# Ternary octonion feed-forward with guarded lag attention on normalised rows

A Trainium2 kernel in raw Bass, and a series of changes to it. Each change is traced through the code, then its result is given.

One list, `units`, is walked by TensorE, ScalarE and VectorE in the same order, and each engine serves a unit in the iteration of its place or in later ones; ScalarE's loop runs to `N + 8`, the other two to `N + 2`. Unit n works in the PSUM bank pair `n % 4` of `acc`, where TensorE writes the products, ScalarE copies quarters out and VectorE adds and subtracts them, mostly in place. The `"T"` units turn staged weights into ternary slots in `wg`, `wu` and `wd`; the `"X"`, `"G"`, `"U"` and `"N"` units carry each group of 256 rows through the feed-forward. GpSimd computes the reciprocal deviations and the low halves of the hidden tiles of all but the last `"U"` unit, and the sync and ScalarE queues issue the loads. Every order across engines, and most orders within one engine, are stated by explicit semaphore counts.

## The inputs

The reference program's inputs, by name, type and shape:

~~~text
L0_attn_x: float32 [1, 2048, 1024]
L0_ffn_w_gate: float32 [8, 341, 128]
L0_ffn_w_up: float32 [8, 341, 128]
L0_ffn_w_down: float32 [8, 128, 341]
~~~

## The kernel

This version passes the check below. Parts that the changes do not touch are left out, as marked.

~~~python
def octonion_ffn_attention_kernel(nc, x, w_gate, w_up, w_down, dft, lag, out):
    import concourse.bass as bass
    from concourse import mybir
    from contextlib import ExitStack
    F32, F16, I32 = mybir.dt.float32, mybir.dt.float16, mybir.dt.int32
    ALU, ACT, AX = mybir.AluOpType, mybir.ActivationFunctionType, mybir.AxisListType
    P = 128
    ROWS, D = x.shape
    NJ, HB, DB = w_gate.shape
    NC = 3
    CH = -(-HB // NC)
    WIDE = tuple(len(range(c, HB, NC)) for c in range(NC))
    T = 256
    NT = T // P
    G = ROWS // T
    NTILE = ROWS // P
    N_W = NJ * HB * DB
    EPS = 1e-5
    XS = 512.0
    HS = 2.0 ** -7
    POWER = 1.0 / 4096.0
    MARGIN = 112.0
    LAG_SCALE = 16.0
    NL = lag.shape[2]
    NQ = dft.shape[1]
    TOP = 6
    STEPS = 35
    UP_SPECTRAL = (((0, 0, 10), (0, 11, 12), (1, 1, 13), (1, 10, 11), (2, 4, 8), (2, 15, 14), (3, 5, 15), (3, 14, 9)),
                   ((0, 6, 12), (0, 7, 8), (1, 12, 13), (1, 13, 9), (2, 2, 14), (2, 3, 10), (3, 8, 15), (3, 9, 11)))
    UP_TERMS = (((0, 18, 1), (0, 19, 5), (1, 20, 3), (1, 23, 6), (2, 16, 2), (2, 21, 4), (3, 17, 7), (3, 22, 0)),
                ((0, 19, 1), (0, 20, 6), (1, 18, 4), (1, 23, 2), (2, 21, 0), (2, 22, 5), (3, 16, 7), (3, 17, 3)))
    DOWN_SPECTRAL = (((0, 2, 9), (0, 9, 13), (1, 3, 12), (1, 8, 8), (2, 6, 11), (2, 13, 15), (3, 7, 14), (3, 12, 10)),
                     ((0, 0, 15), (0, 11, 8), (1, 1, 9), (1, 10, 14), (2, 4, 13), (2, 15, 10), (3, 5, 11), (3, 14, 12)))
    DOWN_TERMS = (((0, 20, 2), (0, 23, 7), (1, 16, 1), (1, 17, 5), (2, 18, 3), (2, 21, 4), (3, 19, 6), (3, 22, 0)),
                  ((0, 21, 2), (0, 24, 4), (1, 19, 0), (1, 20, 7), (2, 22, 5), (2, 23, 1), (3, 18, 6), (3, 25, 3)))
    UP_EIGHTS = ((16, 0, 1, 1), (17, 1, 3, -1), (20, 4, 2, 1), (22, 6, 2, -1))
    DOWN_EIGHTS = ((16, 0, 4, 1), (20, 4, 2, -1), (22, 6, 2, 1), (24, 0, 2, -1))
    NS, NSD = 24, 26
# ... lines 39 to 55 left out
    N = len(units)
    place = {u: n for n, u in enumerate(units)}
    def rank(kinds):
        return {u: i for i, u in enumerate(u for u in units if u[0] in kinds)}
# ... lines 60 to 63 left out
    LAST = len(u_no) - 1
    halves, free_after = {}, {}
    spare = [(i, None) for i in range(8)]
    for u in units:
# ... lines 68 to 71 left out
            free_after[u[1:3]] = [n for _, n in two if n]
        if u[0] == "N":
            spare += [(halves[u[1], c][u[2]], u) for c in range(NC)]
    sum_at, var_at, rstd_at, norm_at, dot_at = {}, {}, {}, {}, {}
    for g in range(2, G):
        a, b = g - 2, g - 1
        sum_at[place["U", a, 2, 0]], sum_at[place["G", a, 2, 1]] = (g, 0), (g, 1)
        var_at[place["U", a, 2, 1]], var_at[place["F", b]] = (g, 0), (g, 1)
        rstd_at[u_no["U", a, 2, 1]] = g
        norm_at[place["G", b, 0, 1]], norm_at[place["U", b, 0, 1]] = (g, 0), (g, 1)
        dot_at[place["N", b - 1, 0]], dot_at[place["X", g, 0]] = (g, 0), (g, 1)
    dot_at[place["T", 1, 0]], dot_at[place["S", 1]] = (0, 0), (0, 1)
    sum_at[place["U", 0, 0, 1]], sum_at[place["T", 0, 1]] = (1, 0), (1, 1)
    var_at[place["T", 1, 1]], var_at[place["F", 0]] = (1, 0), (1, 1)
    rstd_at[2] = 1
    norm_at[place["U", 0, 1, 1]], norm_at[place["T", 0, 2]] = (1, 0), (1, 1)
    dot_at[place["X", 1, 0]], dot_at[place["S", 2]] = (1, 0), (1, 1)
    bound_at = place["N", G - 2, 1]
    ctx = ExitStack()
    with ctx:
        def sb(name, shape, dt):
            return ctx.enter_context(nc.sbuf_tensor(name, shape, dt))
        def sem(name):
            return ctx.enter_context(nc.semaphore(name))
        wg = sb("wg", [P, NC, NS, P], F16)
        wu = sb("wu", [P, NC, NS, P], F16)
        wd = sb("wd", [CH, NSD, NC, DB], F16)
        xop = sb("xop", [P, 2, 2 * NJ, 2, T], F16)
        hop = sb("hop", [P, 8, 2 * NJ, 2, P], F16)
        hx = sb("hx", [P, 4, 4, T], F32)
# ... lines 102 to 144 left out
        slow_xx = slow[:, 4 * D:6 * D]
        slow_acc = slow[:, 6 * D:7 * D]
        slow_junk = slow[:, 7 * D:8 * D]
        slow_mask = slow[:, 8 * D:9 * D]
        slow_top = slow[:, 9 * D:9 * D + 8]
        slow_neg = slow[:, 9 * D + 8:9 * D + 9]
        slow_st = slow[:, 9 * D + 16:9 * D + 32]
        acc = ctx.enter_context(nc.psum_tensor("acc", [P, 4, 2, 512], F32))
        def bank_pair(n, rows=P):
            return acc[0:rows, n % 4, :, :]
        x_in = [sem(f"x_in{t}") for t in range(NT)]; zx_in = [sem(f"zx_in{t}") for t in range(NT)]
        w_in = [sem(f"w_in{m}") for m in range(3)]; tab_in = sem("tab_in"); out_st = sem("out_st")
        const_done = sem("const_done"); pchain = sem("pchain"); zeroed = sem("zeroed"); row_zero = sem("row_zero"); padded = sem("padded"); table_in = sem("table_in")
        abs_done = [sem(f"abs_done{m}") for m in range(3)]
        total_mm = sem("total_mm"); total_read = sem("total_read"); thr_done = [sem(f"thr_done{m}") for m in range(3)]
        wt_mm = sem("wt_mm"); sign_done = sem("sign_done"); tern_done = sem("tern_done"); pairs_done = sem("pairs_done")
        slots_done = sem("slots_done"); eights_done = sem("eights_done"); scales_done = sem("scales_done")
        x_mm = sem("x_mm"); spec_mm = sem("spec_mm"); term_mm = sem("term_mm"); dft_mm = sem("dft_mm"); lag_mm = sem("lag_mm"); flag_mm = sem("flag_mm")
        copied = sem("copied"); l1_done = sem("l1_done"); y_done = sem("y_done")
        xhi_done = sem("xhi_done"); xhs_done = sem("xhs_done"); xlo_done = sem("xlo_done"); x_ready = sem("x_ready"); fold_done = sem("fold_done")
        silu_done = sem("silu_done"); h_done = sem("h_done"); hhi_done = sem("hhi_done"); h_free = sem("h_free")
        hpair_done = sem("hpair_done"); hs_done = sem("hs_done"); hhs_done = sem("hhs_done"); h_ready = sem("h_ready")
        sum_done = sem("sum_done"); mean_done = sem("mean_done"); var_done = sem("var_done");
        newton = sem("newton"); ln_done = sem("ln_done"); norm_done = sem("norm_done"); dot_done = sem("dot_done")
        power_done = sem("power_done"); bound_done = sem("bound_done"); z_done = sem("z_done"); tail_pair = sem("tail_pair"); tail_sum = sem("tail_sum"); tail_ready = sem("tail_ready"); out_done = sem("out_done")
        chain = sem("chain"); flag_sum = sem("flag_sum"); flag_done = sem("flag_done"); dve_tick = sem("dve_tick")
        s_sem = {n: sem("slow_" + n) for n in ("x_in", "ex_in", "dve", "act", "st", "ob")}
        s_lag = sem("slow_lag"); s_add = sem("slow_add")
        x_rows = x.rearrange("(n p) d -> n p d", p=P)
        out_rows = out.rearrange("(n p) d -> n p d", p=P)
        block = ctx.enter_context(nc.Block())
        def half_of(c_halves, first, level):
            a, b = c_halves
            return hop[0:CH, a:b + 1:b - a, first:first + 4, level, :]
        def by_tile(a):
            return a.rearrange("p i (b t) -> p b i t", t=P)
        @block.sync
        def _(sp):
            for t in range(NT):
                sp.dma_start(xr[:, t, :], x_rows[t, :, :]).then_inc(x_in[t], 16)
            for lo, hi in ((0, 96), (96, 112), (112, 113)):
                if lo == 96:
                    sp.wait_ge(row_zero, 2)
                sp.dma_start(stage[1][lo:hi, :].rearrange("p (j e) -> p j e", j=NJ),
                             w_up[:, NC * lo:NC * hi, :].rearrange("j (p c) d -> p j (c d)", c=NC)).then_inc(w_in[1], 16)
            sp.dma_start(stage[1][113:114, :].rearrange("p (j e) -> p j e", j=NJ)[:, :, 0:2 * DB],
                         w_up[:, NC * 113:HB, :].rearrange("j (p c) d -> p j (c d)", c=2)).then_inc(w_in[1], 16)
            sp.dma_start(down_stage, w_down.rearrange("j o h -> o j h")).then_inc(w_in[2], 16)
            sp.dma_start(dft_sb[:, :, :], dft).then_inc(tab_in, 16)
            sp.dma_start(lag_sb[:, :, :], lag).then_inc(tab_in, 16)
            def load_x(g):
                sp.wait_ge(x_mm, x_no["X", g - 1, 1] + 1)
                sp.wait_ge(dot_done, NT * g)
                for t in range(NT):
                    sp.dma_start(xr[:, t, :], x_rows[NT * g + t, :, :]).then_inc(x_in[t], 16)
            load_x(1)
            load_x(2)
            sp.wait_ge(slots_done, len(t_no))
            sp.wait_ge(eights_done, len(t_no))
            for t in range(NT):
                sp.dma_start(zx[:, t, :], x_rows[t, :, :]).then_inc(zx_in[t], 16)
            for g in range(G):
                for t in range(NT):
                    k = NT * g + t
                    sp.wait_ge(out_done, k + 1)
                    sp.dma_start(out_rows[k, :, :], zx[:, t, :]).then_inc(out_st, 16)
                    if g < G - 1:
                        sp.wait_ge(out_st, 16 * (k + 1))
                        sp.dma_start(zx[:, t, :], x_rows[k + NT, :, :]).then_inc(zx_in[t], 16)
                    if t == 0 and g + 3 < G:
                        load_x(g + 3)
            sp.wait_ge(out_st, 16 * NTILE)
            sp.nop()
        @block.tensor
        def _(pe):
            pe.wait_ge(const_done, 2)
            def bank_free(u):
                kind = u[0]
# ... lines 223 to 228 left out
                elif kind == "X":
                    pe.wait_ge(x_ready, x_no[u] + 1)
                elif kind == "F":
                    pe.wait_ge(bound_done, f_no[u] + 1)
# ... lines 233 to 273 left out
            for n in range(N + 2):
                if n < N:
# ... lines 276 to 279 left out
                    if kind in "GU":
# ... lines 281 to 283 left out
                        if u == ("G", 0, 0, 0):
                            pe.wait_ge(padded, 2)
                        if kind == "G" and u[2:] == (0, 0):
                            pe.wait_ge(x_ready, 2 * u[1] + 2)
# ... lines 288 to 301 left out
                    elif kind == "F":
                        if u[1] == 0:
                            pe.wait_ge(tab_in, 32)
                        pe.wait_ge(fold_done, u[1] + 1)
                        pe.wait_ge(xhs_done, x_no["X", u[1], 0] + 1)
                        for m in range(NQ):
                            for q in range(NQ):
# ... lines 309 to 312 left out
                    elif kind == "T":
                        _, m, c = u
                        if c == 0:
                            pe.wait_ge(w_in[m], 64 if m < 2 else 16)
                        for j in range(NJ):
                            if m < 2:
# ... lines 319 to 324 left out
                    elif kind == "S":
                        pe.wait_ge(abs_done[u[1]], 2 if u[1] == 0 else 1)
                        nc.tensor.matmul(acc[:, n % 4, 0, 0:2], ones[:, :], asum[:, u[1], :], start=True, stop=True).then_inc(total_mm, 1)
                    elif kind == "R":
                        pe.wait_ge(flag_sum, 1)
                        nc.tensor.matmul(acc[:, n % 4, 0, 0:1], ones[:, :], fs[:, :], start=True, stop=True).then_inc(flag_mm, 1)
                if n >= 2:
                    u = units[n - 2]
# ... lines 333 to 342 left out
                                last = nc.tensor.matmul(acc[:, (n - 2) % 4, 1, NL * t:NL * (t + 1)], pw[:, m, P * t:P * (t + 1)], lag_sb[:, m, :],
                                                        start=t == 0 and m == 0, stop=t == NT - 1 and m == NQ - 1)
                        last.then_inc(lag_mm, 1)
        @block.scalar
        def _(act):
            for lo, hi in ((0, 96), (96, 112), (112, 113)):
                if lo == 96:
                    act.wait_ge(row_zero, 1)
                act.dma_start(stage[0][lo:hi, :].rearrange("p (j e) -> p j e", j=NJ),
                              w_gate[:, NC * lo:NC * hi, :].rearrange("j (p c) d -> p j (c d)", c=NC)).then_inc(w_in[0], 16)
            act.dma_start(stage[0][113:114, :].rearrange("p (j e) -> p j e", j=NJ)[:, :, 0:2 * DB],
                          w_gate[:, NC * 113:HB, :].rearrange("j (p c) d -> p j (c d)", c=2)).then_inc(w_in[0], 16)
            act.wait_ge(const_done, 2)
            nc.scalar.activation(junk[:, 0:1], ones[:, 0:1], ACT.Silu).then_inc(table_in, 1)
            act.wait_ge(table_in, 1)
            def row_sum(g, t):
                k = NT * g + t
                act.wait_ge(x_in[t], 16 * (g + 1))
                if k:
                    act.wait_ge(sum_done, k)
                if g:
                    act.wait_ge(var_done, NT * g)
                nc.scalar.activation(junk[:, :], xr[:, t, :], ACT.Copy, accum_out=sm[:, k:k + 1]).then_inc(sum_done, 1)
                if t == NT - 1:
                    act.wait_ge(sum_done, k + 1)
                    nc.scalar.activation(nm[:, NT * g:NT * g + NT], sm[:, NT * g:NT * g + NT], ACT.Copy, scale=-1.0 / D).then_inc(mean_done, 1)
            def row_var(g, t):
                k = NT * g + t
                act.wait_ge(mean_done, g + 1)
                act.wait_ge(sum_done, NT * g + NT)
                if k:
                    act.wait_ge(var_done, k)
                nc.scalar.activation(junk[:, :], xr[:, t, :], ACT.Square, bias=nm[:, k:k + 1], accum_out=vr[:, k:k + 1]).then_inc(var_done, 1)
            def normalise(g, t):
                k = NT * g + t
                act.wait_ge(ln_done, g + 1)
                nc.scalar.activation(xr[:, t, :], xr[:, t, :], ACT.Identity, bias=nmrs[:, k:k + 1], scale=rs[:, k:k + 1]).then_inc(norm_done, 1)
            def absolute(m):
                act.wait_ge(w_in[m], 64 if m < 2 else 16)
                act.wait_ge(zeroed, 1)
                whole = NJ * NC * DB
                if m == 0:
                    nc.scalar.activation(abs_junk[0:CH, whole // 2:whole], stage[0][0:CH, whole // 2:whole], ACT.Abs, accum_out=asum[0:CH, 0, 1:2]).then_inc(abs_done[0], 1)
                elif m == 1:
                    act.wait_ge(abs_done[0], 2)
                    nc.scalar.activation(abs_junk[0:CH, 0:whole], stage[1][0:CH, :], ACT.Abs, accum_out=asum[0:CH, 1, 0:1]).then_inc(abs_done[1], 1)
                else:
                    act.wait_ge(abs_done[1], 1)
                    nc.scalar.activation(abs_junk[:, 0:NJ * HB], stage[2], ACT.Abs, accum_out=asum[:, 2, 0:1]).then_inc(abs_done[2], 1)
            def signs(n, u):
                _, m, c = u
                k = t_no[u]
                rows, cols = (P, WIDE[c]) if m < 2 else (WIDE[c], DB)
                act.wait_ge(wt_mm, k + 1)
                act.wait_ge(thr_done[m], 1)
                if k >= 2:
                    act.wait_ge(pairs_done, k - 1)
                    act.wait_ge(eights_done, k - 1)
                for b in range(2):
                    nc.scalar.activation(wt[k % 2][0:rows, 4 * b:4 * b + 4, 0:cols],
                                         acc[0:rows, n % 4, b, :].rearrange("p (j d) -> p j d", j=4)[:, :, 0:cols],
                                         ACT.Sign, bias=thr[0:rows, m:m + 1]).then_inc(sign_done, 1)
            def eights(u):
                _, m, c = u
                k = t_no[u]
                act.wait_ge(tern_done, 2 * k + 2)
                for slot, j, count, sign in UP_EIGHTS if m < 2 else DOWN_EIGHTS:
                    if m < 2:
                        dst = (wg, wu)[m][:, c, slot:slot + count, 0:WIDE[c]]
                        src = wt[k % 2][:, j:j + count, 0:WIDE[c]]
                    else:
                        dst = wd[0:WIDE[c], slot:slot + count, c, :]
                        src = wt[k % 2][0:WIDE[c], j:j + count, :]
                    last = nc.scalar.activation(dst, src, ACT.Copy, scale=8.0 * sign)
                last.then_inc(eights_done, 1)
            for n in range(N + 8):
# ... lines 419 to 437 left out
                if n < N:
# ... lines 439 to 447 left out
                    if kind in "GUNX":
# ... lines 449 to 452 left out
                        if kind == "X":
                            act.wait_ge(x_mm, x_no[u] + 1)
                            nc.scalar.activation(pk[:, q % 2, :, :], pair[:, :, T:2 * T], ACT.Copy, scale=XS).then_inc(copied, 1)
                            nc.scalar.activation(xop[:, u[1] % 2, 4 * u[2]:4 * u[2] + 4, 0, :], pair.rearrange("p b (i t) -> p (b i) t", t=T),
                                                 ACT.Copy, scale=XS).then_inc(xhi_done, 1)
                        else:
                            act.wait_ge(spec_mm, prod_no[u] + 1)
                            if kind == "N":
                                nc.scalar.activation(pk[:, q % 2, :, :].rearrange("p y (i t) -> p y i t", t=P),
                                                     pair.rearrange("p y (s t) -> p y s t", t=P)[:, :, 1::2, :], ACT.Copy).then_inc(copied, 1)
                            else:
                                nc.scalar.activation(pk[0:CH, q % 2, :, :], pair[0:CH, :, T:2 * T], ACT.Copy).then_inc(copied, 1)
                    if kind == "F":
                        act.wait_ge(dft_mm, f_no[u] + 1)
                        nc.scalar.activation(pw[:, :, :].rearrange("p m t -> p (m t)"), acc[:, n % 4, 0, :], ACT.Square, scale=POWER).then_inc(power_done, 1)
                    if u == ("T", 1, 0):
                        absolute(1)
                    if u == ("G", 0, 0, 0):
                        absolute(2)
                if 2 <= n < N + 2 and units[n - 2][0] == "G":
                    u = units[n - 2]
                    m = g_no[u]
                    pair = bank_pair(n - 2, CH)
                    act.wait_ge(term_mm, prod_no[u] + 1)
                    if m >= 4:
                        act.wait_ge(h_free, m - 3)
                    if m == 0:
                        act.wait_ge(scales_done, 1)
                        act.wait_ge(abs_done[2], 1)
                    four = pair.rearrange("p b (i t) -> p (b i) t", t=T)
                    if u[3] == 0:
                        nc.scalar.activation(hx[0:CH, m % 4, 0:3, :], four[:, 0:3, :], ACT.Silu, scale=gsc[0:CH, :])
                        nc.scalar.activation(hx[0:CH, m % 4, 3, :], four[:, 3, :], ACT.Silu, scale=ngsc[0:CH, :]).then_inc(silu_done, 1)
                    else:
                        nc.scalar.activation(hx[0:CH, m % 4, :, :], four, ACT.Silu, scale=gsc[0:CH, :]).then_inc(silu_done, 1)
                if 1 <= n <= N:
                    u = units[n - 1]
                    if u[0] == "X":
                        act.wait_ge(y_done, 4 * quad_no[u] + 4)
                        nc.scalar.activation(xop[:, u[1] % 2, NJ + 4 * u[2]:NJ + 4 * u[2] + 4, 0, :],
                                             bank_pair(n - 1).rearrange("p b (i t) -> p (b i) t", t=T), ACT.Copy).then_inc(xhs_done, 1)
                    if u[0] == "T":
                        signs(n - 1, u)
                        eights(u)
                    if u[0] == "N":
                        _, g, t = u
                        k = NT * g + t
                        act.wait_ge(zx_in[t], 16 * (g + 1))
                        nc.scalar.activation(zx[:, t, :], zx[:, t, :], ACT.Identity, bias=nmrs[:, k:k + 1], scale=onep[:, k:k + 1]).then_inc(z_done, 1)
                if n in sum_at:
                    row_sum(*sum_at[n])
                if n in var_at:
                    row_var(*var_at[n])
                if n in norm_at:
                    normalise(*norm_at[n])
            act.wait_ge(flag_done, 1)
# ... lines 509 to 522 left out
        def _(dve):
            count = [0]
            def link(ins):
                count[0] += 1
                ins.then_inc(chain, 1)
                dve.wait_ge(chain, count[0])
            nc.vector.memset(asum[:, :, :], 0.0).then_inc(zeroed, 1)
            for wm in (wg, wu):
                nc.vector.memset(wm[:, :, :, WIDE[2]:P], 0.0).then_inc(padded, 1)
            dve.wait_ge(padded, 2)
            dve.wait_ge(zeroed, 1)
            def thresholds(n, m):
                dve.wait_ge(total_mm, m + 1)
                nc.vector.tensor_reduce(tot[:, m:m + 1], acc[:, n % 4, 0, 0:2], AX.X, ALU.add).then_inc(total_read, 1)
                dve.wait_ge(total_read, m + 1)
                nc.vector.tensor_scalar_mul(thr[:, m:m + 1], tot[:, m:m + 1], 0.5 / N_W).then_inc(thr_done[m], 1)
                dve.wait_ge(thr_done[m], 1)
            def up_scales():
                nc.vector.tensor_scalar_mul(gsc[:, :], thr[:, 0:1], 0.5 / XS)
                nc.vector.tensor_scalar_mul(ngsc[:, :], thr[:, 0:1], -0.5 / XS)
                link(nc.vector.reciprocal(hsc[:, :], thr[:, 0:1]))
                link(nc.vector.tensor_scalar_mul(nhsc[:, :], hsc[:, :], -HS / (8.0 * XS)))
                nc.vector.tensor_scalar_mul(hsc[:, :], hsc[:, :], HS / (8.0 * XS)).then_inc(scales_done, 1)
                dve.wait_ge(scales_done, 1)
            def out_scales():
                link(nc.vector.tensor_scalar(osc[:, :], thr[:, 0:1], thr[:, 1:2], 2.0 / HS, ALU.mult, ALU.mult))
                link(nc.vector.tensor_tensor(osc[:, :], osc[:, :], thr[:, 2:3], ALU.mult))
                link(nc.vector.tensor_scalar_mul(nosc[:, :], osc[:, :], -1.0))
            def weight_slots(n, u):
# ... lines 552 to 565 left out
                nc.vector.tensor_tensor(s[:, 0:3:2, :, :], two[:, :, 0, :, :], two[:, :, 1, :, :], ALU.add)
                nc.vector.tensor_tensor(s[:, 1:4:2, :, :], two[:, :, 0, :, :], two[:, :, 1, :, :], ALU.subtract).then_inc(pairs_done, 1)
                dve.wait_ge(pairs_done, k + 1)
                for op, (a, alu) in enumerate(((0, ALU.add), (0, ALU.subtract), (1, ALU.add), (1, ALU.subtract))):
# ... lines 570 to 575 left out
            def dot(g, t):
                k = NT * g + t
                dve.wait_ge(norm_done, NT * g + NT)
                if k:
                    dve.wait_ge(dot_done, k)
                nc.vector.scalar_tensor_tensor(dj[:, :], xr[:, t, 0:D // 2], 1.0, xr[:, t, D // 2:D], ALU.mult, ALU.mult,
                                               accum_out=dots[:, k:k + 1]).then_inc(dot_done, 1)
            def bound():
                dve.wait_ge(bound_done, G)
                dve.wait_ge(ln_done, G)
                dve.wait_ge(dot_done, NTILE)
                link(nc.vector.tensor_tensor(hb[:, :], rs[:, :], rs[:, :], ALU.mult))
                link(nc.vector.tensor_scalar(hb[:, :], hb[:, :], -LAG_SCALE * D * EPS, LAG_SCALE * D, ALU.mult, ALU.add))
                link(nc.vector.scalar_tensor_tensor(hb[:, :], dots[:, :], -2.0 * LAG_SCALE, hb[:, :], ALU.mult, ALU.add))
                link(nc.vector.tensor_tensor(hb[:, :], hb[:, :], dmin[:, :], ALU.min))
                link(nc.vector.tensor_scalar(hb[:, :], hb[:, :], MARGIN * LAG_SCALE, None, ALU.is_lt))
                nc.vector.tensor_reduce(fs[:, :], hb[:, :], AX.X, ALU.add).then_inc(flag_sum, 1)
# ... lines 593 to 603 left out
                    room = [bd[0:rows, q % 2, i, :] for i in range(2)]
                return four, odd, room
            def first_adds(n, u):
                kind, q = u[0], quad_no[u]
                (p0, p1, p2, _), (o1, o3), (b, d) = quad_parts(n, u)
                if kind == "X" and u[2] == 1:
                    b, d = d, b
                dve.wait_ge(copied, q + 1)
                if q >= 2:
                    dve.wait_ge(y_done, 4 * q - 4)
                if kind == "X":
                    nc.vector.scalar_tensor_tensor(b, p2, XS, o3, ALU.mult, ALU.add).then_inc(l1_done, 1)
                    dve.wait_ge(xlo_done, x_no[u] + 1)
                    nc.vector.scalar_tensor_tensor(p1, p0, XS, o1, ALU.mult, ALU.subtract).then_inc(l1_done, 1)
                    nc.vector.scalar_tensor_tensor(d, p2, XS, o3, ALU.mult, ALU.subtract).then_inc(l1_done, 1)
                    dve.wait_ge(l1_done, 4 * q + 2)
                    nc.vector.scalar_tensor_tensor(p0, p0, XS, o1, ALU.mult, ALU.add).then_inc(l1_done, 1)
                else:
                    nc.vector.tensor_tensor(b, p2, o3, ALU.add).then_inc(l1_done, 1)
                    nc.vector.tensor_tensor(p1, p0, o1, ALU.subtract).then_inc(l1_done, 1)
                    nc.vector.tensor_tensor(d, p2, o3, ALU.subtract).then_inc(l1_done, 1)
                    dve.wait_ge(l1_done, 4 * q + 2)
                    nc.vector.tensor_tensor(p0, p0, o1, ALU.add).then_inc(l1_done, 1)
            def second_adds(n, u):
                kind, q = u[0], quad_no[u]
                (p0, p1, p2, p3), _, (b, d) = quad_parts(n, u)
                dve.wait_ge(l1_done, 4 * q + 3)
                if kind == "X" and u[2] == 1:
                    if u[1] > 0:
                        dve.wait_ge(dft_mm, u[1])
                    nc.vector.tensor_tensor(fold1[:, :], p1, b, ALU.add).then_inc(fold_done, 1)
                if kind == "N":
                    nc.vector.tensor_tensor(p3, p1, d, ALU.subtract).then_inc(y_done, 1)
                    dve.wait_ge(l1_done, 4 * q + 4)
                    nc.vector.tensor_tensor(p2, p0, b, ALU.subtract).then_inc(y_done, 1)
                    dve.wait_ge(y_done, 4 * q + 1)
                    nc.vector.tensor_tensor(p1, p1, d, ALU.add).then_inc(y_done, 1)
                    dve.wait_ge(y_done, 4 * q + 2)
                    nc.vector.tensor_tensor(p0, p0, b, ALU.add).then_inc(y_done, 1)
                elif kind == "X":
                    nc.vector.scalar_tensor_tensor(p3, p1, -1.0, d, ALU.mult, ALU.add).then_inc(y_done, 1)
                    dve.wait_ge(l1_done, 4 * q + 4)
                    nc.vector.scalar_tensor_tensor(p2, p0, -1.0, b, ALU.mult, ALU.add).then_inc(y_done, 1)
                    dve.wait_ge(y_done, 4 * q + 1)
                    if u[2] == 1:
                        dve.wait_ge(fold_done, u[1] + 1)
                    nc.vector.tensor_tensor(p1, p1, d, ALU.add).then_inc(y_done, 1)
                    dve.wait_ge(y_done, 4 * q + 2)
                    nc.vector.tensor_tensor(p0, p0, b, ALU.add).then_inc(y_done, 1)
                elif u[3] == 0:
                    nc.vector.scalar_tensor_tensor(p3, p1, -1.0, d, ALU.mult, ALU.subtract).then_inc(y_done, 1)
                    dve.wait_ge(l1_done, 4 * q + 4)
                    nc.vector.scalar_tensor_tensor(p2, p0, -1.0, b, ALU.mult, ALU.subtract).then_inc(y_done, 1)
                    dve.wait_ge(y_done, 4 * q + 1)
                    nc.vector.scalar_tensor_tensor(p1, p1, -1.0, d, ALU.mult, ALU.add).then_inc(y_done, 1)
                    dve.wait_ge(y_done, 4 * q + 2)
                    nc.vector.scalar_tensor_tensor(p0, p0, -1.0, b, ALU.mult, ALU.add).then_inc(y_done, 1)
                else:
                    nc.vector.tensor_tensor(p3, p1, d, ALU.add).then_inc(y_done, 1)
                    dve.wait_ge(l1_done, 4 * q + 4)
                    nc.vector.tensor_tensor(p2, p0, b, ALU.add).then_inc(y_done, 1)
                    dve.wait_ge(y_done, 4 * q + 1)
                    nc.vector.tensor_tensor(p1, p1, d, ALU.subtract).then_inc(y_done, 1)
                    dve.wait_ge(y_done, 4 * q + 2)
                    nc.vector.tensor_tensor(p0, p0, b, ALU.subtract).then_inc(y_done, 1)
            def split_last(v):
                _, g, c, Y = v
# ... lines 671 to 675 left out
                nc.vector.tensor_tensor(four[:, 0:3:2, :], h[:, 0:4:2, :], h[:, 1:4:2, :], ALU.add)
                nc.vector.tensor_tensor(four[:, 1:4:2, :], h[:, 0:4:2, :], h[:, 1:4:2, :], ALU.subtract).then_inc(tail_pair, 1)
                dve.wait_ge(tail_pair, 1)
                nc.vector.tensor_tensor(sums[:, 0:2, :], four[:, 0:2, :], four[:, 2:4, :], ALU.add)
                nc.vector.tensor_tensor(sums[:, 2:4, :], four[:, 0:2, :], four[:, 2:4, :], ALU.subtract).then_inc(tail_sum, 1)
                dve.wait_ge(hhi_done, LAST + 1)
                nc.vector.tensor_tensor(half_of(halves[g, c], 4 * Y, 1), by_tile(h), half_of(halves[g, c], 4 * Y, 0), ALU.subtract)
                dve.wait_ge(hhs_done, LAST + 1)
                dve.wait_ge(tail_sum, 1)
                nc.vector.tensor_tensor(half_of(halves[g, c], NJ + 4 * Y, 1), by_tile(sums), half_of(halves[g, c], NJ + 4 * Y, 0), ALU.subtract).then_inc(tail_ready, 1)
                dve.wait_ge(tail_ready, 1)
            for n in range(N + 2):
                u = units[n] if n < N else ("",)
                kind = u[0]
                if kind == "X":
                    four = bank_pair(n).rearrange("p b (i t) -> p (b i) t", t=T)
                    at = 4 * u[2]
                    dve.wait_ge(xhi_done, x_no[u] + 1)
                    nc.vector.scalar_tensor_tensor(xop[:, u[1] % 2, at:at + 4, 1, :], four, XS, xop[:, u[1] % 2, at:at + 4, 0, :], ALU.mult, ALU.subtract).then_inc(xlo_done, 1)
                if u == ("T", 0, 0):
                    dve.wait_ge(w_in[0], 64)
                    half = NJ * NC * DB // 2
                    nc.vector.tensor_reduce(asum[0:CH, 0, 0:1], stage[0][0:CH, 0:half], AX.X, ALU.add, apply_absolute_value=True).then_inc(abs_done[0], 1)
                    dve.wait_ge(ln_done, 1)
                    nc.vector.tensor_scalar(xr[:, 1, :], xr[:, 1, :], nm[:, 1:2], rs[:, 1:2], ALU.add, ALU.mult).then_inc(norm_done, 1)
                if kind and kind in "GUNX":
                    first_adds(n, u)
                if n >= 2:
                    v = units[n - 2]
                    if v[0] == "U":
                        m = u_no[v]
                        dve.wait_ge(term_mm, prod_no[v] + 1)
                        dve.wait_ge(silu_done, m + 1)
                        nc.vector.scalar_tensor_tensor(hx[0:CH, m % 4, :, :], hx[0:CH, m % 4, :, :], (hsc, nhsc)[v[3]][0:CH, :],
                                                       bank_pair(n - 2, CH).rearrange("p b (i t) -> p (b i) t", t=T), ALU.mult, ALU.mult).then_inc(h_done, 1)
                        if m == LAST:
                            split_last(v)
# ... lines 713 to 717 left out
                        dve.wait_ge(z_done, n_no[v] + 1)
                        nc.vector.scalar_tensor_tensor(res[:, 0, :, :], pair[:, 0, :, :], osc[:, :], res[:, 0, :, :], ALU.mult, ALU.add)
                        nc.vector.scalar_tensor_tensor(res[:, 1, 0:3, :], pair[:, 1, 0:3, :], osc[:, :], res[:, 1, 0:3, :], ALU.mult, ALU.add)
                        nc.vector.scalar_tensor_tensor(res[:, 1, 3, :], pair[:, 1, 3, :], nosc[:, :], res[:, 1, 3, :], ALU.mult, ALU.add).then_inc(out_done, 1)
                    elif v[0] == "F":
                        dve.wait_ge(lag_mm, f_no[v] + 1)
                        nc.vector.tensor_reduce(dmin[:, NT * v[1]:NT * v[1] + NT], acc[:, (n - 2) % 4, 1, :].rearrange("p (t l) -> p t l", t=NT),
                                                AX.X, ALU.min).then_inc(bound_done, 1)
                if kind and kind in "GUNX":
                    second_adds(n, u)
                if kind == "S":
                    thresholds(n, u[1])
                    if u[1] == 0:
                        up_scales()
                    if u[1] == 2:
                        out_scales()
                if kind == "R":
                    dve.wait_ge(flag_mm, 1)
                    nc.vector.tensor_copy(flag[:, :], acc[:, n % 4, 0, 0:1]).then_inc(flag_done, 1)
                if 1 <= n <= N:
                    v = units[n - 1]
                    if v[0] == "X":
                        at = NJ + 4 * v[2]
                        dve.wait_ge(xhs_done, x_no[v] + 1)
                        nc.vector.tensor_tensor(xop[:, v[1] % 2, at:at + 4, 1, :], bank_pair(n - 1).rearrange("p b (i t) -> p (b i) t", t=T),
                                                xop[:, v[1] % 2, at:at + 4, 0, :], ALU.subtract).then_inc(x_ready, 1)
                    if v[0] == "T":
                        weight_slots(n - 1, v)
# ... lines 746 to 754 left out
                    def then(ins):
                        step[0] += 1
                        ins.then_inc(s_sem["dve"], 1)
                        dve.wait_ge(s_sem["dve"], STEPS * n + step[0])
                        dve.sem_inc(dve_tick, 1)
# ... lines 760 to 805 left out
        def _(pool):
            for m in range(2):
                nc.gpsimd.memset(up_stage[m][96:CH, :, 2, :], 0.0).then_inc(row_zero, 1)
                pool.wait_ge(row_zero, m + 1)
            nc.gpsimd.memset(ident[:, :], 0.0).then_inc(pchain, 1)
            nc.gpsimd.memset(ones[:, :], 1.0).then_inc(const_done, 1)
            pool.wait_ge(pchain, 1)
            nc.gpsimd.affine_select(out=ident[:, :], in_=ident[:, :], compare_op=ALU.not_equal, fill=1.0, base=0,
                                    pattern=[[-1, P]], channel_multiplier=1).then_inc(const_done, 1)
            nc.gpsimd.memset(mh[:, :], -0.5).then_inc(pchain, 1)
            pool.wait_ge(pchain, 2)
            def rstd(g):
                two = slice(NT * g, NT * g + NT)
                pool.wait_ge(var_done, NT * g + NT)
                if g:
                    pool.wait_ge(ln_done, g)
                nc.gpsimd.tensor_scalar(vr[:, two], vr[:, two], 1.0 / D, EPS, ALU.mult, ALU.add).then_inc(newton, 1)
                pool.wait_ge(newton, 6 * g + 1)
                nc.gpsimd.tensor_tensor(r0[:, :], vr[:, two], mh[:, :], ALU.pow).then_inc(newton, 1)
                pool.wait_ge(newton, 6 * g + 2)
                nc.gpsimd.tensor_tensor(rr[:, :], r0[:, :], r0[:, :], ALU.mult).then_inc(newton, 1)
                pool.wait_ge(newton, 6 * g + 3)
                nc.gpsimd.tensor_tensor(rr[:, :], rr[:, :], vr[:, two], ALU.mult).then_inc(newton, 1)
                pool.wait_ge(newton, 6 * g + 4)
                nc.gpsimd.tensor_scalar(rr[:, :], rr[:, :], -0.5, 1.5, ALU.mult, ALU.add).then_inc(newton, 1)
                pool.wait_ge(newton, 6 * g + 5)
                nc.gpsimd.tensor_tensor(rs[:, two], r0[:, :], rr[:, :], ALU.mult).then_inc(newton, 1)
                pool.wait_ge(newton, 6 * g + 6)
                nc.gpsimd.tensor_tensor(nmrs[:, two], nm[:, two], rs[:, two], ALU.mult)
                nc.gpsimd.tensor_scalar_add(onep[:, two], rs[:, two], 1.0).then_inc(ln_done, 1)
            rstd(0)
            for u, m in u_no.items():
                if m == LAST:
                    break
                _, g, c, Y = u
                if m in rstd_at:
                    rstd(rstd_at[m])
                h = hx[0:CH, m % 4, :, :]
                pool.wait_ge(h_done, m + 1)
                if m:
                    pool.wait_ge(hs_done, 2 * m)
                nc.gpsimd.tensor_tensor(hs[:, 4:8:2, :], h[:, 0:4:2, :], h[:, 1:4:2, :], ALU.add)
                nc.gpsimd.tensor_tensor(hs[:, 5:8:2, :], h[:, 0:4:2, :], h[:, 1:4:2, :], ALU.subtract).then_inc(hpair_done, 1)
                pool.wait_ge(hpair_done, m + 1)
                if m:
                    pool.wait_ge(h_ready, m)
                nc.gpsimd.tensor_tensor(hs[:, 0:2, :], hs[:, 4:6, :], hs[:, 6:8, :], ALU.add).then_inc(hs_done, 1)
                nc.gpsimd.tensor_tensor(hs[:, 2:4, :], hs[:, 4:6, :], hs[:, 6:8, :], ALU.subtract).then_inc(hs_done, 1)
                pool.wait_ge(hhi_done, m + 1)
                nc.gpsimd.tensor_tensor(half_of(halves[g, c], 4 * Y, 1), by_tile(h), half_of(halves[g, c], 4 * Y, 0), ALU.subtract).then_inc(h_free, 1)
                pool.wait_ge(hhs_done, m + 1)
                pool.wait_ge(hs_done, 2 * m + 2)
                nc.gpsimd.tensor_tensor(half_of(halves[g, c], NJ + 4 * Y, 1), by_tile(hs[:, 0:4, :]), half_of(halves[g, c], NJ + 4 * Y, 0), ALU.subtract).then_inc(h_ready, 1)
def kernel(L0_attn_x, L0_ffn_w_gate, L0_ffn_w_up, L0_ffn_w_down):
    import numpy as _np
# ... lines 861 to 863 left out
    L, P = 1024, 128
# ... lines 865 to 882 left out
    args = [nc.dram_tensor(n, a.shape, _mybir.dt.from_np(a.dtype), kind="ExternalInput").ap() for n, a in arrays.items()]
    out = nc.dram_tensor("out_y", (2048, L), _mybir.dt.float32, kind="ExternalOutput").ap()
# ... lines 885 to 888 left out
~~~

## The check

Each version is built for the chip and then run in the instruction-level simulator with its race detector on. The run must end, and the outputs must be finite and agree with the reference within bounds. A version can fail by a data race (a PSUM bank conflict among them), a semaphore race, a deadlock, NaN or inf, wrong values, a read of memory that it has not written, or a refusal by the build. The simulator fills memory that was never written with NaN and refuses most reads of bytes that still belong to an earlier tile.

## Change 1, to the kernel above

~~~diff
--- before.py
+++ after.py
@@ -182,6 +182,7 @@
         def _(sp):
             for t in range(NT):
                 sp.dma_start(xr[:, t, :], x_rows[t, :, :]).then_inc(x_in[t], 16)
+            sp.wait_ge(w_in[0], 64)
             for lo, hi in ((0, 96), (96, 112), (112, 113)):
                 if lo == 96:
                     sp.wait_ge(row_zero, 2)
@@ -462,6 +463,8 @@
                                                      pair.rearrange("p y (s t) -> p y s t", t=P)[:, :, 1::2, :], ACT.Copy).then_inc(copied, 1)
                             else:
                                 nc.scalar.activation(pk[0:CH, q % 2, :, :], pair[0:CH, :, T:2 * T], ACT.Copy).then_inc(copied, 1)
+                    if u == ("X", 0, 1):
+                        eights(units[0])
                     if kind == "F":
                         act.wait_ge(dft_mm, f_no[u] + 1)
                         nc.scalar.activation(pw[:, :, :].rearrange("p m t -> p (m t)"), acc[:, n % 4, 0, :], ACT.Square, scale=POWER).then_inc(power_done, 1)
@@ -493,7 +496,8 @@
                                              bank_pair(n - 1).rearrange("p b (i t) -> p (b i) t", t=T), ACT.Copy).then_inc(xhs_done, 1)
                     if u[0] == "T":
                         signs(n - 1, u)
-                        eights(u)
+                        if n > 1:
+                            eights(u)
                     if u[0] == "N":
                         _, g, t = u
                         k = NT * g + t
@@ -613,6 +617,10 @@
                     dve.wait_ge(y_done, 4 * q - 4)
                 if kind == "X":
                     nc.vector.scalar_tensor_tensor(b, p2, XS, o3, ALU.mult, ALU.add).then_inc(l1_done, 1)
+                    four = bank_pair(n).rearrange("p b (i t) -> p (b i) t", t=T)
+                    at = 4 * u[2]
+                    dve.wait_ge(xhi_done, x_no[u] + 1)
+                    nc.vector.scalar_tensor_tensor(xop[:, u[1] % 2, at:at + 4, 1, :], four, XS, xop[:, u[1] % 2, at:at + 4, 0, :], ALU.mult, ALU.subtract).then_inc(xlo_done, 1)
                     dve.wait_ge(xlo_done, x_no[u] + 1)
                     nc.vector.scalar_tensor_tensor(p1, p0, XS, o1, ALU.mult, ALU.subtract).then_inc(l1_done, 1)
                     nc.vector.scalar_tensor_tensor(d, p2, XS, o3, ALU.mult, ALU.subtract).then_inc(l1_done, 1)
@@ -687,11 +695,6 @@
             for n in range(N + 2):
                 u = units[n] if n < N else ("",)
                 kind = u[0]
-                if kind == "X":
-                    four = bank_pair(n).rearrange("p b (i t) -> p (b i) t", t=T)
-                    at = 4 * u[2]
-                    dve.wait_ge(xhi_done, x_no[u] + 1)
-                    nc.vector.scalar_tensor_tensor(xop[:, u[1] % 2, at:at + 4, 1, :], four, XS, xop[:, u[1] % 2, at:at + 4, 0, :], ALU.mult, ALU.subtract).then_inc(xlo_done, 1)
                 if u == ("T", 0, 0):
                     dve.wait_ge(w_in[0], 64)
                     half = NJ * NC * DB // 2
@@ -727,7 +730,7 @@
                     second_adds(n, u)
                 if kind == "S":
                     thresholds(n, u[1])
-                    if u[1] == 0:
+                    if u[1] == 1:
                         up_scales()
                     if u[1] == 2:
                         out_scales()
~~~

The change delays the `w_up` loads, defers the first unit's `eights` to `("X", 0, 1)`, moves the `xop` low-part subtraction into `first_adds`, and moves `up_scales` to the second `S` unit. Two things are to be checked: whether that subtraction reads `four` before anything overwrites it, and whether `wt[0]` stays intact, with `tern_done` reachable, until the deferred `eights` runs.

In `first_adds` the moved subtraction stands after the line that fills `b` and before the lines that overwrite `p1` and `p0`, so `four` still holds the products. `wt[0]` is next written by `signs` for k = 2, behind `act.wait_ge(eights_done, k - 1)`, a count that the deferred call itself supplies. `weight_slots` for that unit is called at n = 1, ahead of `("X", 0, 1)`. Both places hold.

At an `"X"` unit ScalarE reads the bank pair twice: the `pk` copy increments `copied`, then the `xop` copy of the whole pair increments `xhi_done`. The removed lines made VectorE wait for `xhi_done` before its first touch of the pair. Now that first touch is the `b` line, which reads `p2` with `dve.wait_ge(copied, q + 1)` as its only ScalarE count.

`copied` rises when the first copy ends, while the second copy still has both banks to read. The Trainium skill's PSUM page says that two engines in one bank and quadrant collide, reads against reads included, without arbitration. The `xhi_done` wait comes one instruction after that read.

Verdict: it fails with a data race.

Result: the version failed with a data race.

~~~text
PsumBankConflict: PSUM bank conflict (core 0): DVE READ(acc) and the earlier Activation READ(acc) both use PSUM bank 5, partitions 0-31, and nothing orders them: the earlier instruction is Activation instruction #16 and engine DVE is only synchronized with Activation instructions through #15. Two engines may not access one 2048-byte PSUM bank within the same 32-partition quadrant at the same time, reads included and whether or not their bytes overlap (here partitions 0-127 on Activation and 0-127 on DVE): the bank is one single-ported RAM per partition and the hardware does not arbitrate. On trn2 the NEFF runs to completion and NRT reports TRAINIUM_NC_ERROR_TYPE_PSUM_COLLISION (NRT_EXEC_COMPLETED_WITH_ERR, code 1004), a colliding read can return corrupted data and a colliding Activation or DVE write is mostly dropped; measured for every pairing of a PE write, an Activation read or write and a DVE read or write in one block, clean across quadrants and across banks. Order the two with a semaphore wait, or put them on different banks. (neuron-cc's scheduler fences such pairs, in a pass concourse does not run; Tile serializes the accesses to each PSUM bank.)
[cut]
~~~

## Change 2, to the kernel above

~~~diff
--- before.py
+++ after.py
@@ -352,9 +352,8 @@
                               w_gate[:, NC * lo:NC * hi, :].rearrange("j (p c) d -> p j (c d)", c=NC)).then_inc(w_in[0], 16)
             act.dma_start(stage[0][113:114, :].rearrange("p (j e) -> p j e", j=NJ)[:, :, 0:2 * DB],
                           w_gate[:, NC * 113:HB, :].rearrange("j (p c) d -> p j (c d)", c=2)).then_inc(w_in[0], 16)
-            act.wait_ge(const_done, 2)
-            nc.scalar.activation(junk[:, 0:1], ones[:, 0:1], ACT.Silu).then_inc(table_in, 1)
-            act.wait_ge(table_in, 1)
+            act.wait_ge(zeroed, 1)
+            nc.scalar.activation(junk[:, 0:1], asum[:, 0, 0:1], ACT.Silu)
             def row_sum(g, t):
                 k = NT * g + t
                 act.wait_ge(x_in[t], 16 * (g + 1))
~~~

The change makes the warm-up Silu read `asum` after `zeroed` instead of `ones` after `const_done`, and removes its `table_in` increment and wait. Two things are to be checked: whether the warm-up's read of `asum[:, 0, 0:1]` is ordered before VectorE's `tensor_reduce` writes there, and whether its write to `junk` is ordered before the next write to `junk`.

The warm-up waits for `zeroed` at 1, so it reads written zeros. VectorE's `tensor_reduce` into `asum[0:CH, 0, 0:1]` waits for `w_in[0]` at 64, the counts of four `w_gate` loads that ScalarE's queue issued before the warm-up. The warm-up increments nothing, so its read is unordered against that write. This fault is met second, since the reduction needs all four loads to land, the last issued just before the warm-up, while the next `junk` write needs one load that the sync queue issues first.

The warm-up also writes `junk[:, 0:1]`. The next writer is `row_sum(0, 0)`, because `row_var` needs the `mean_done` that `row_sum` gives. With k = 0 and g = 0 both `if` waits are skipped, which leaves `act.wait_ge(x_in[t], 16 * (g + 1))`, one load from the sync queue. That count says nothing of the warm-up, and the `table_in` pair that did is gone.

`row_sum` then writes `junk[:, :]`, column 0 included, with no semaphore that orders the two writes. `junk` takes discarded elements, so a chip would lose no value; by the check's rule it is a data race.

Verdict: it fails with a data race.

Result: the version failed with a data race.

~~~text
RaceCondition: Single-core race (core 0)
WRITE(junk) without proper synchronization with prior op WRITE(junk) which is Activation instruction #5, but this WRITE is only synchronized with Activation instructions through #0.
Prior Instruction I-6959 : ACT Activation wait:S[zeroed]>=1 out=[dt.float16@junk_set:[[1024, 128], [1, 1]]] in=[dt.float32@few_set:[[24, 128], [1, 1]], 0, 1, 0] func=ActivationFunctionType.Silu 
Current Instruction I-6961 : ACT Activation wait:S[x_in0]>=16 out=[dt.float16@junk_set:[[1024, 128], [1, 1024]], dt.float32@sm_set:[[16, 128], [1, 1]]] in=[dt.float32@xr_set:[[2048, 128], [1, 1024]], 0, 1, 0] func=ActivationFunctionType.Copy  update:S[sum_done]++1
~~~

## Change 3, to the kernel above

This one passes the check and is taken as given; later changes start from it.

~~~diff
--- before.py
+++ after.py
@@ -81,11 +81,11 @@
         norm_at[place["G", b, 0, 1]], norm_at[place["U", b, 0, 1]] = (g, 0), (g, 1)
         dot_at[place["N", b - 1, 0]], dot_at[place["X", g, 0]] = (g, 0), (g, 1)
     dot_at[place["T", 1, 0]], dot_at[place["S", 1]] = (0, 0), (0, 1)
-    sum_at[place["U", 0, 0, 1]], sum_at[place["T", 0, 1]] = (1, 0), (1, 1)
-    var_at[place["T", 1, 1]], var_at[place["F", 0]] = (1, 0), (1, 1)
-    rstd_at[2] = 1
-    norm_at[place["U", 0, 1, 1]], norm_at[place["T", 0, 2]] = (1, 0), (1, 1)
-    dot_at[place["X", 1, 0]], dot_at[place["S", 2]] = (1, 0), (1, 1)
+    sum_at[place["G", 0, 0, 0]], sum_at[place["G", 0, 0, 1]] = (1, 0), (1, 1)
+    var_at[place["U", 0, 0, 0]], var_at[place["U", 0, 0, 1]] = (1, 0), (1, 1)
+    rstd_at[1] = 1
+    norm_at[place["U", 0, 1, 0]], norm_at[place["G", 0, 1, 1]] = (1, 0), (1, 1)
+    dot_at[place["T", 0, 2]], dot_at[place["T", 1, 2]] = (1, 0), (1, 1)
     bound_at = place["N", G - 2, 1]
     ctx = ExitStack()
     with ctx:
@@ -154,7 +154,7 @@
             return acc[0:rows, n % 4, :, :]
         x_in = [sem(f"x_in{t}") for t in range(NT)]; zx_in = [sem(f"zx_in{t}") for t in range(NT)]
         w_in = [sem(f"w_in{m}") for m in range(3)]; tab_in = sem("tab_in"); out_st = sem("out_st")
-        const_done = sem("const_done"); pchain = sem("pchain"); zeroed = sem("zeroed"); row_zero = sem("row_zero"); padded = sem("padded"); table_in = sem("table_in")
+        const_done = sem("const_done"); pchain = sem("pchain"); zeroed = sem("zeroed"); row_zero = sem("row_zero"); padded = sem("padded")
         abs_done = [sem(f"abs_done{m}") for m in range(3)]
         total_mm = sem("total_mm"); total_read = sem("total_read"); thr_done = [sem(f"thr_done{m}") for m in range(3)]
         wt_mm = sem("wt_mm"); sign_done = sem("sign_done"); tern_done = sem("tern_done"); pairs_done = sem("pairs_done")
@@ -352,9 +352,6 @@
                               w_gate[:, NC * lo:NC * hi, :].rearrange("j (p c) d -> p j (c d)", c=NC)).then_inc(w_in[0], 16)
             act.dma_start(stage[0][113:114, :].rearrange("p (j e) -> p j e", j=NJ)[:, :, 0:2 * DB],
                           w_gate[:, NC * 113:HB, :].rearrange("j (p c) d -> p j (c d)", c=2)).then_inc(w_in[0], 16)
-            act.wait_ge(const_done, 2)
-            nc.scalar.activation(junk[:, 0:1], ones[:, 0:1], ACT.Silu).then_inc(table_in, 1)
-            act.wait_ge(table_in, 1)
             def row_sum(g, t):
                 k = NT * g + t
                 act.wait_ge(x_in[t], 16 * (g + 1))
~~~

## Change 4, on top of change 3

~~~diff
--- before.py
+++ after.py
@@ -464,7 +464,7 @@
                         nc.scalar.activation(pw[:, :, :].rearrange("p m t -> p (m t)"), acc[:, n % 4, 0, :], ACT.Square, scale=POWER).then_inc(power_done, 1)
                     if u == ("T", 1, 0):
                         absolute(1)
-                    if u == ("G", 0, 0, 0):
+                    if u == ("G", 0, 0, 1):
                         absolute(2)
                 if 2 <= n < N + 2 and units[n - 2][0] == "G":
                     u = units[n - 2]
@@ -610,6 +610,10 @@
                     dve.wait_ge(y_done, 4 * q - 4)
                 if kind == "X":
                     nc.vector.scalar_tensor_tensor(b, p2, XS, o3, ALU.mult, ALU.add).then_inc(l1_done, 1)
+                    four = bank_pair(n).rearrange("p b (i t) -> p (b i) t", t=T)
+                    at = 4 * u[2]
+                    dve.wait_ge(xhi_done, x_no[u] + 1)
+                    nc.vector.scalar_tensor_tensor(xop[:, u[1] % 2, at:at + 4, 1, :], four, XS, xop[:, u[1] % 2, at:at + 4, 0, :], ALU.mult, ALU.subtract).then_inc(xlo_done, 1)
                     dve.wait_ge(xlo_done, x_no[u] + 1)
                     nc.vector.scalar_tensor_tensor(p1, p0, XS, o1, ALU.mult, ALU.subtract).then_inc(l1_done, 1)
                     nc.vector.scalar_tensor_tensor(d, p2, XS, o3, ALU.mult, ALU.subtract).then_inc(l1_done, 1)
~~~

The change moves `absolute(2)` from `("G", 0, 0, 0)` to `("G", 0, 0, 1)` and adds a second `xop` low-part subtraction inside `first_adds`, keeping the one in the main loop. Two things are to be checked: whether each `xlo_done` wait still covers the subtraction it guards, and whether `absolute(2)` is issued before ScalarE waits for `abs_done[2]` at the first Silu.

Each `"X"` unit now increments `xlo_done` twice, once in the main loop and once in `first_adds`, while `dve.wait_ge(xlo_done, x_no[u] + 1)` still counts one. For `x_no` 0 the main-loop subtraction alone meets it; for `x_no` 1 the threshold of 2 is met before either of its subtractions. The write of `p1` that follows is therefore not ordered after the second subtraction's read of `four`. This place is broken.

The `absolute(2)` branch stands ahead of the Silu part of an iteration, and the first Silu is issued two iterations after the place of `("G", 0, 0, 0)`; the move is in time if the place of `("G", 0, 0, 1)` is at most two further on, which the printed lines do not settle. TensorE starts `("G", 0, 0, 0)` only after `x_ready` reaches 2, so group 0's `"X"` units come earlier and their fault is met first.

There, the second subtraction writes the same `xop[:, u[1] % 2, at:at + 4, 1, :]` as the first. Between them stand waits for `copied` and `xhi_done`, both ScalarE counts; the `xlo_done` wait comes only after the second. Both compute equal values, so a chip would keep the right bytes, but the two VectorE writes of `xop` are unordered.

Verdict: it fails with a data race.

Result: the version failed with a data race.

~~~text
RaceCondition: Single-core race (core 0)
WRITE(xop) without proper synchronization with prior op WRITE(xop) which is DVE instruction #21, but this WRITE is only synchronized with DVE instructions through #16.
Prior Instruction I-8223 : DVE TensorScalarPtr wait:S[xhi_done]>=1 out=[dt.float16@xop_set+256:[[16384, 128], [512, 4], [1, 256]]] in=[dt.float32@acc_set+2048:[[4096, 128], [1, 1024]], 512, dt.float16@xop_set:[[16384, 128], [512, 4], [1, 256]]] op0=AluOpType.mult reverse0=False op1=AluOpType.subtract reverse1=False apply_transpose=False is_tensor_scalar_addr=False is_scalar_tensor_tensor=True is_tensor_tensor_scan=False negate_second_output=False  update:S[xlo_done]++1
[cut]
~~~
